# A change to a kernel

A Trainium2 kernel in raw Bass. Each change is traced through the code before it is run; then its result is given, and at the end why.

## The inputs

From the reference program:

~~~python
kernel_name = 'mk_dlrm_tower_d1_rec_r8_51d1a9'
~~~

The reference program's inputs, by name, type and shape:

~~~text
dense_ctx: float32 [512, 16]
ids: int32 [512, 8]
tbl_0: float32 [1250, 1024]
tbl_1: float32 [1250, 1024]
tbl_2: float32 [1250, 1024]
tbl_3: float32 [1250, 1024]
tbl_4: float32 [12500, 1024]
tbl_5: float32 [1250, 1024]
tbl_6: float32 [1250, 1024]
tbl_7: float32 [1250, 1024]
W_top1: float32 [1040, 512]
b_top1: float32 [512]
W_top2: float32 [512, 256]
b_top2: float32 [256]
W_top3: float32 [256, 1]
L0_rec_Wn1: float32 [1024, 1024]
L0_rec_bn1: float32 [1024]
L0_rec_Wn2: float32 [1024, 1024]
L0_rec_bn2: float32 [1024]
L0_rec_Wa1: float32 [2048, 1024]
L0_rec_ba1: float32 [1024]
L0_rec_Wa2: float32 [1024, 1024]
L0_rec_ba2: float32 [1024]
L0_rec_Wo1: float32 [2048, 1024]
L0_rec_bo1: float32 [1024]
L0_rec_Wo2: float32 [1024, 1024]
L0_rec_bo2: float32 [1024]
L0_rec_not_idx: int32 [2]
L0_rec_and_pairs: int32 [2, 2]
L0_rec_or_pairs: int32 [1, 2]
~~~

## The kernel

This version passes the check below.

~~~python
from contextlib import ExitStack
import concourse.bass as bass
from concourse import mybir
ALU = mybir.AluOpType
ACT = mybir.ActivationFunctionType
AX = mybir.AxisListType
F32 = mybir.dt.float32
F32R = mybir.dt.float32r
I32 = mybir.dt.int32
P = 128
B = 512
H = 1024
KT = H // P
BT = B // P
NF = 8
NSLOT = 8
NPAIR = 3
NQ = 4
QUAD = P // NQ
QW = H // NQ
NG = B // QUAD
GU = NG // KT
UW = GU * QUAD
BH = B // 2
MB, TB = 4, 4
WR = 4
RR = 2
D1, D2 = 512, 256
KD = 16 + 1
WARM_UP = 56
S_N1, S_N2, S_PAIR, S_L2, S_T1, S_T2, S_T3 = 0, 16, 32, 80, 88, 92, 94
C_N2, C_PAIR, C_L2, C_T1, C_T2 = 16, 24, 72, 88, 92
N_CHUNK = 93
U_REST, U_SLOT = 16, 24
V_N1, V_N2, V_A1, V_A2, V_O1, V_O2, V_T2, V_W3 = 0, 8, 16, 24, 32, 40, 48, 50
NV = 52
A0_FROM = 8
REST_AT = {**{g: 1 for g in range(4, 8)}, **{g: 2 + g % 2 for g in range(8, 16)}, 16: 3, 17: 3, 18: 2}
REST_TR = (11, 14, 17, 20)
REST_RING = 3
REST_STEPS, _n = {}, 0
for _g in sorted(REST_AT):
    REST_STEPS[_g] = range(_n, _n + REST_AT[_g])
    _n += REST_AT[_g]
def not_chunk_ahead(g):
    if g < C_N2:
        return g + 3
    u = g % 8
    if u in (0, 5, 6, 7):
        return C_N2 + (g - S_N2) // 8 * 4 + (u - 1 if u else 3)
    return None
def program(nc, table, ids, fields, chunks, vectors, dense, w_dense, out, offsets):
    V = table.shape[0]
    chunk_rows = chunks.rearrange("c p n -> (c p) n")
    quarter_rows = table.rearrange("v (q c) -> (v q) c", q=NQ)
    with ExitStack() as ctx:
        base = (nc.sbuf_base + 63) // 64 * 64
        used = [base]
        def place(name, shape, dt, at=None):
            size = 4
            for n in shape[1:]:
                size *= n
            if at is None:
                at = used[0]
                used[0] += (size + 31) // 32 * 32
            return nc.alloc_sbuf_tensor_at(name, shape, dt, offset=at)
        SPLIT = 2 * KT * B * 4
        area = [used[0] + i * SPLIT for i in range(4)]
        used[0] += 4 * SPLIT
        at_a, at_b, at_c, at_d = area
        xs = [place("x0_split", [P, 2, KT, B], F32R, at_a), place("x1_split", [P, 2, KT, B], F32R, at_b)]
        us = [place("u0_split", [P, 2, KT, B], F32R, at_c), place("u1_split", [P, 2, KT, B], F32R, at_d)]
        not_out = place("not_out", [P, 2, KT, B], F32, at_a)
        slot_split = [place("slot_even", [P, 2, KT, B], F32R, at_b), place("slot_odd", [P, 2, KT, B], F32R, at_c)]
        or_split = place("or_split", [P, 2, KT, B], F32R, at_a)
        and_split = place("and_split", [P, 2, KT, B], F32R, at_b)
        z_split = place("z_split", [P, 2, KT, B], F32R, at_c)
        rows1 = place("rows_input1", [P, NG, KT, QUAD], F32, at_d)
        partial = place("partial", [P, KT, B], F32, at_d)
        and_sum = place("and_sum", [P, KT, B], F32, at_d + SPLIT // 2)
        h1_split = place("h1_split", [P, 2, D1 // P, B], F32R, at_d)
        top2_split = place("top2_split", [P, 2, KT * P], F32R, at_a)
        h2 = place("h2", [P, D2 // P, B], F32, at_d + SPLIT // 2)
        y = place("y", [P, BT], F32, at_d + SPLIT // 2 + D2 // P * B * 4)
        at_rows = used[0]
        rows0 = place("rows_input0", [P, BT, H], F32)
        rest_ring = place("rest_ring", [P, REST_RING, H], F32, at_rows)
        rest_acc = place("rest_acc", [P, H], F32, at_rows + REST_RING * H * 4)
        slot_rows = place("slot_rows", [P, NG, KT, QUAD], F32, at_rows)
        dense_raw = place("dense_raw", [KD, B + D1], F32, at_rows)
        dense_split = place("dense_split", [3 * QUAD, B + D1], F32R, at_rows + (B + D1) * 4)
        z_add = place("z_add", [P, KT, B], F32)
        rest_sum = z_add[:, :, B - P:]
        w_raw = place("w_raw", [P, RR, KT * P], F32)
        w_split = place("w_split", [P, WR, 2, KT * P], F32R)
        ident = place("ident", [P, P], F32)
        vec = place("vec", [P, NV], F32)
        z_bias = place("z_bias", [P, KT], F32)
        ids_sb = place("ids_sb", [P, BT, NF], I32)
        fields_i = place("fields_i", [P, NSLOT], I32)
        fields_f = place("fields_f", [P, NSLOT], F32)
        field_no = place("field_no", [P, NF], F32)
        offs = place("offs", [P, NF], F32)
        row_no = place("row_no", [P, BT, NF], F32)
        onehot = place("onehot", [P, NSLOT, NF], F32)
        picked = place("picked", [P, BT, NF], F32)
        row0 = place("row0", [P, BT], F32)
        row0_idx = place("row0_idx", [P, BT], I32)
        quad_no = place("quad_no", [P, 1], F32)
        picked1 = place("picked1", [P, NG, NF], F32)
        row1 = place("row1", [P, NG], F32)
        row1_idx = place("row1_idx", [P, NG], I32)
        ids_q = place("ids_q", [P, NG, NF], I32)
        row_q = place("row_q", [P, NG, NF], F32)
        picked_q = place("picked_q", [P, 2 * NPAIR, NG, NF], F32, at_d + SPLIT // 2)
        slot_row = place("slot_row", [P, 2 * NPAIR, NG], F32)
        slot_idx = place("slot_idx", [P, 2 * NPAIR, NG], I32)
        past_end = place("past_end", [P, 1], F32)
        is_t0 = place("is_t0", [P, NSLOT], F32)
        is_t1 = place("is_t1", [P, NSLOT], F32)
        which_t = place("which_t", [P, NSLOT], I32)
        w_sel = place("w_sel", [P, NSLOT], F32)
        w_emb = place("w_emb", [P, NSLOT], F32)
        paired = place("paired", [P, NF], F32)
        notted = place("notted", [P, NF], F32)
        remain = place("remain", [P, NF], F32)
        w_row = place("w_row", [P, NF], F32)
        rest_row = place("rest_row", [P, BT, NF], F32)
        rest_idx = place("rest_idx", [P, BT, NF], I32)
        w_not = place("w_not", [P, 2, NF], F32)
        w_t = place("w_t", [P, 2], F32)
        not_same = place("not_same", [P, 1], F32)
        n_rest = place("n_rest", [P, 1], F32)
        inv_count = place("inv_count", [P, 1], F32)
        nc.sbuf_tensor("fence", [P, used[0] - nc.sbuf_base], mybir.dt.uint8).__enter__()
        acc = [ctx.enter_context(nc.psum_tensor(f"acc{i}", [P, B], F32)) for i in range(MB)]
        tps = [ctx.enter_context(nc.psum_tensor(f"tps{i}", [P, BT, P], F32)) for i in range(TB)]
        def sem(name):
            return ctx.enter_context(nc.semaphore(name))
        ids_in = sem("ids_in")
        vec_in = sem("vec_in")
        dense_in = sem("dense_in")
        raw_in = [sem(f"raw_in{i}") for i in range(RR)]
        w_hi = sem("w_hi")
        w_lo = sem("w_lo")
        consts_set = sem("consts_set")
        prep = sem("prep")
        idx_set = sem("idx_set")
        quads_in = sem("quads_in")
        rows_in = [sem(f"rows_in{t}") for t in range(BT)]
        slot_in = [sem(f"slot_in{n}") for n in range(KT)]
        tp_done = sem("tp_done")
        selected = sem("selected")
        rest_in = [sem(f"rest_in{r}") for r in range(REST_RING)]
        rest_summed = sem("rest_summed")
        tr_done = sem("tr_done")
        rest_tr = sem("rest_tr")
        tr_free = [sem(f"tr_free{i}") for i in range(TB)]
        op_hi = sem("op_hi")
        mm_done = sem("mm_done")
        acc_free = [sem(f"acc_free{i}") for i in range(MB)]
        hid_hi = sem("hid_hi")
        t_added = sem("t_added")
        pair_in = sem("pair_in")
        and_hi = sem("and_hi")
        and_lo = sem("and_lo")
        or_hi = sem("or_hi")
        z_fin = sem("z_fin")
        z_in = sem("z_in")
        z_hi = sem("z_hi")
        dense_zero = sem("dense_zero")
        dense_hi = sem("dense_hi")
        dense_lo = sem("dense_lo")
        h1_hi = sem("h1_hi")
        y_set = sem("y_set")
        stored = sem("stored")
        def bank_of(h):
            return tps[h % TB][:].rearrange("p t b -> p (t b)")
        def input0_unit(n, part):
            b, m = divmod(n, TB)
            return xs[0][:, part, 2 * m:2 * m + 2, b * BH:(b + 1) * BH], bank_of(n).rearrange("p (k b) -> p k b", k=2)
        def unit_of(s, h, part):
            if s == 0:
                return slot_split[0][:, part, h, :], bank_of(h)
            dst = xs[1] if s < 0 else slot_split[s % 2]
            return dst[:, part, :, h * UW:(h + 1) * UW], bank_of(h).rearrange("p (k b) -> p k b", k=KT)
        block = ctx.enter_context(nc.Block())
        @block.sync
        def _(sp):
            sp.dma_start(ids_sb[:], ids.rearrange("(t p) f -> p t f", p=P)).then_inc(ids_in, 16)
            sp.dma_start(fields_i[:], fields.partition_broadcast(P)).then_inc(ids_in, 16)
            def load(chunk, c, r, first=False):
                if not first:
                    sp.wait_ge(w_lo, c - 1)
                sp.dma_start(w_raw[:, r, :], chunk_rows[bass.ds(chunk * P, P), :]).then_inc(raw_in[r], 16)
            load(0, 0, 0, first=True)
            for q in range(NQ):
                sp.dma_start(ids_q[q * QUAD:(q + 1) * QUAD], ids.rearrange("(g r) f -> r g f", r=QUAD)).then_inc(quads_in, 16)
            load(1, 1, 1, first=True)
            sp.dma_start(vec[:], vectors).then_inc(vec_in, 16)
            with sp.Fori(1, 20) as i:
                for r in range(RR):
                    load(i * 2 + r, i * 2 + r, r)
            with sp.Fori(20, 44) as i:
                for r in range(RR):
                    load(i * 2 + (r - 16), i * 2 + r, r)
            for c in range(C_T1, N_CHUNK):
                load(c - 16, c, c % RR)
            sp.wait_ge(y_set, 1)
            sp.dma_start(out.rearrange("(p t) o -> p (t o)", t=BT), y[:]).then_inc(stored, 16)
            sp.wait_ge(stored, 16)
        @block.gpsimd
        def _(pool):
            for f in range(NF):
                pool.memset(offs[:, f:f + 1], float(offsets[f]))
                pool.memset(field_no[:, f:f + 1], float(f))
            pool.memset(ident[:], 0.0).then_inc(consts_set, 1)
            pool.wait_ge(consts_set, 1)
            pool.affine_select(out=ident[:], in_=ident[:], compare_op=ALU.not_equal, fill=1.0, base=0,
                               pattern=[[-1, P]], channel_multiplier=1).then_inc(consts_set, 1)
            for q in range(NQ):
                pool.wait_ge(consts_set, 2 + q)
                pool.memset(quad_no[q * QUAD:(q + 1) * QUAD, :], float(q)).then_inc(consts_set, 1)
            def gather(dst, src, idx, landed):
                pool.indirect_dma_start(dst, None, src, bass.IndirectOffsetOnAxis(ap=idx, axis=0),
                                        bounds_check=src.shape[0] - 1, oob_is_err=False).then_inc(landed, 16)
            pool.wait_ge(idx_set, 1)
            for t in range(BT):
                gather(rows0[:, t, :], table, row0_idx[:, t:t + 1], rows_in[t])
            pool.wait_ge(idx_set, 2)
            for g in range(NG):
                gather(rows1[:, g].rearrange("p k c -> p (k c)"), quarter_rows, row1_idx[:, g:g + 1], slot_in[g // GU])
            pool.wait_ge(idx_set, 3)
            pool.wait_ge(tr_done, KT)
            for n in range(BT * NF):
                r = n % REST_RING
                if n >= REST_RING:
                    pool.wait_ge(rest_summed, n - REST_RING + 1)
                gather(rest_ring[:, r, :], table, rest_idx[:, n // NF, n % NF:n % NF + 1], rest_in[r])
            pool.wait_ge(idx_set, 4)
            pool.wait_ge(rest_tr, 2 * BT)
            for s in range(2 * NPAIR):
                for n in range(KT):
                    if s == 1:
                        pool.wait_ge(tp_done, 2 * KT)
                    elif s > 1:
                        pool.wait_ge(tp_done, s * KT + n + 1)
                    for g in range(GU * n, GU * (n + 1)):
                        gather(slot_rows[:, g].rearrange("p k c -> p (k c)"), quarter_rows,
                               slot_idx[:, s, g:g + 1], slot_in[n])
            pool.wait_ge(tp_done, (1 + 2 * NPAIR) * KT)
            pool.memset(dense_split[:].bitcast(F32), 0.0).then_inc(dense_zero, 1)
            pool.dma_start(dense_raw[:, 0:B], dense).then_inc(dense_in, 16)
            pool.dma_start(dense_raw[:, B:B + D1], w_dense).then_inc(dense_in, 16)
        @block.tensor
        def _(pe):
            def product(bank, w, x, k, wk, start, stop, cols=slice(0, B)):
                lhs = [w[:, p, wk * P:(wk + 1) * P] for p in range(2)]
                for n, (a, b) in enumerate(((0, 0), (0, 1), (1, 0))):
                    ins = pe.matmul(acc[bank][:, cols], lhs[a], x[:, b, k, cols], start=start and n == 0, stop=stop and n == 2)
                return ins
            w_place = [w_split[:, i] for i in range(WR)]
            def input0_blocks(n, half):
                b, m = divmod(n, TB)
                t = 2 * b + half
                for i in range(2):
                    k = 2 * m + i
                    ins = pe.transpose(tps[m][:, 2 * i + half, :], rows0[:, t, k * P:(k + 1) * P], ident[:])
                if half == 1:
                    ins.then_inc(tr_done, 1)
            def rest_units(t):
                pe.wait_ge(rest_summed, NF * (t + 1))
                for q in range(2):
                    n = U_REST + 2 * t + q
                    pe.wait_ge(tr_free[n % TB], n // TB)
                    for i in range(4):
                        ins = pe.transpose(tps[n % TB][:, i, :], rest_sum[:, 4 * q + i, :], ident[:])
                    ins.then_inc(rest_tr, 1)
            pe.wait_ge(consts_set, 2)
            for _ in range(WARM_UP):
                pe.transpose(tps[TB - 1][:, 0, :], ident[:], ident[:])
            for half in range(2):
                pe.wait_ge(rows_in[half], 16)
                for n in range(TB):
                    input0_blocks(n, half)
            for b in range(2):
                for m in range(TB):
                    if b == 0 and m >= 2:
                        for n in (2 * m, 2 * m + 1):
                            pe.wait_ge(tr_free[n % TB], 1)
                            for half in range(2):
                                if n == TB:
                                    pe.wait_ge(rows_in[2 + half], 16)
                                input0_blocks(n, half)
                    pe.wait_ge(tr_free[m], b + 1)
                    for g in range(2):
                        if b + m == 0:
                            pe.wait_ge(w_lo, g + 1)
                        for k in (2 * m, 2 * m + 1):
                            ins = product(g, w_place[g], xs[0], k, k, k == 0, k == KT - 1, slice(b * BH, (b + 1) * BH))
                        if b == 1 and m == TB - 1:
                            ins.then_inc(mm_done, 1)
            for g in range(2, S_N2):
                if g in REST_TR:
                    rest_units(REST_TR.index(g))
                pe.wait_ge(w_lo, g + 1)
                if g >= MB:
                    pe.wait_ge(acc_free[g % MB], g // MB)
                if g == KT:
                    pe.wait_ge(tr_free[TB - 1], U_REST // TB)
                for k in range(KT):
                    ins = product(g % MB, w_place[g % WR], xs[g // KT], k, k, k == 0, k == KT - 1)
                ins.then_inc(mm_done, 1)
            for g in range(16):
                f, c = g % 8 // 4, C_N2 + g // 8 * 4 + g % 4
                if S_N2 + g in REST_TR:
                    rest_units(REST_TR.index(S_N2 + g))
                pe.wait_ge(acc_free[MB - 1], 2 * (f + 1))
                pe.wait_ge(w_lo, c + 1)
                pe.wait_ge(acc_free[g % MB], (S_N2 + g) // MB)
                for k in range(KT):
                    ins = product(g % MB, w_place[c % WR], us[f], k, k, k == 0, k == KT - 1)
                ins.then_inc(mm_done, 1)
            def slot_steps(s, par):
                for h in range(KT):
                    pe.wait_ge(w_lo, s * KT + (C_PAIR + h + 1))
                    pe.wait_ge(acc_free[h % MB], s * 2 + (S_PAIR + h) // MB)
                    for k in range(KT):
                        if h == 0 and isinstance(s, int) and s == 0:
                            if k >= 5:
                                pe.wait_ge(tr_free[k % TB], (U_SLOT + k) // TB + 1)
                            elif k == 0:
                                pe.wait_ge(tr_free[0], (U_SLOT + 4) // TB + 1)
                        elif h == 0 and k == 0:
                            pe.wait_ge(tr_free[TB - 1], s * 2 + ((U_SLOT + KT - 1) // TB + 1))
                        ins = product(h % MB, w_place[(C_PAIR + h) % WR], slot_split[par], k, k, k == 0, k == KT - 1)
                    ins.then_inc(mm_done, 1)
            slot_steps(0, 0)
            slot_steps(1, 1)
            with pe.Fori(1, NPAIR) as i:
                slot_steps(i * 2, 0)
                slot_steps(i * 2 + 1, 1)
            with pe.Fori(0, 2) as hh:
                for u in range(4):
                    pe.wait_ge(acc_free[u], hh + S_L2 // 4)
                    for part, x in enumerate((and_split, or_split)):
                        w = 2 * u + part
                        pe.wait_ge(w_lo, hh * 8 + (C_L2 + w + 1))
                        for k in range(KT):
                            if part == 0 and k == 0:
                                pe.wait_ge(and_lo, KT)
                            if part == 1 and k in (0, KT - 1):
                                pe.wait_ge(acc_free[2 + k // (KT - 1)], S_L2 // MB)
                            ins = product(u, w_place[w % WR], x, k, k, part + k == 0, part == 1 and k == KT - 1)
                    ins.then_inc(mm_done, 1)
            for j in range(D1 // P):
                pe.wait_ge(w_lo, C_T1 + j + 1)
                pe.wait_ge(acc_free[j], (S_T1 + j) // 4)
                pe.wait_ge(acc_free[2], S_T1 // MB)
                for k in range(KT - 1):
                    product(j, w_place[j], z_split, k, k, k == 0, False)
            pe.wait_ge(dense_lo, 1)
            pe.wait_ge(acc_free[3], S_T1 // MB)
            for j in range(D1 // P):
                product(j, w_place[j], z_split, KT - 1, KT - 1, False, False)
                pe.matmul(acc[j][:], dense_split[:, B + j * P:B + (j + 1) * P], dense_split[:, 0:B],
                          start=False, stop=True).then_inc(mm_done, 1)
            K2 = D1 // P
            pe.wait_ge(w_lo, C_T2 + 1)
            for k in range(K2):
                pe.wait_ge(acc_free[k], S_T2 // MB)
                if k == 0:
                    pe.wait_ge(acc_free[1], S_T2 // MB)
                for j in range(D2 // P):
                    ins = product(j, top2_split[:], h1_split, k, j * K2 + k, k == 0, k == K2 - 1)
                    if k == K2 - 1:
                        ins.then_inc(mm_done, 1)
            pe.wait_ge(vec_in, 16)
            pe.wait_ge(acc_free[2], S_T3 // MB)
            for j in range(D2 // P):
                pe.wait_ge(acc_free[j], S_T2 // MB + 1)
            for t in range(BT):
                for k in range(D2 // P):
                    ins = pe.matmul(acc[2][:, t:t + 1], h2[:, k, :].rearrange("p (b t) -> p t b", t=BT)[:, t, :],
                                    vec[:, V_W3 + k:V_W3 + k + 1], start=k == 0, stop=k == D2 // P - 1)
            ins.then_inc(mm_done, 1)
        @block.scalar
        def _(act):
            def weights_hi(dst, rw, landed, steps):
                act.wait_ge(raw_in[rw], landed)
                if steps > 0:
                    act.wait_ge(mm_done, steps)
                act.copy(dst[:, 0, :], w_raw[:, rw, :]).then_inc(w_hi, 1)
            def chunk_hi(c, steps):
                weights_hi(w_split[:, c % WR], c % RR, 16 * (c // RR + 1), steps)
            def slot_chunk_hi(s, h):
                c = C_PAIR + h + 3
                weights_hi(w_split[:, c % WR], c % RR, s * 64 + 16 * (c // RR + 1), s * KT + (S_PAIR + h))
            def slot_operand_hi(s, h):
                if s < 0:
                    act.wait_ge(tp_done, h + 1)
                else:
                    act.wait_ge(selected, s * KT + h + 1)
                dst, bank = unit_of(s, h, 0)
                act.copy(dst, bank).then_inc(op_hi, 1)
            for c in range(2):
                chunk_hi(c, 0)
            for n in range(KT):
                if n == TB:
                    chunk_hi(2, 0)
                act.wait_ge(tr_done, n + 1)
                dst, bank = input0_unit(n, 0)
                act.copy(dst, bank).then_inc(op_hi, 1)
            act.wait_ge(vec_in, 16)
            def move_rest(t):
                for q in range(2):
                    n = U_REST + 2 * t + q
                    act.wait_ge(rest_tr, 2 * t + q + 1)
                    act.copy(z_add[:, 4 * q:4 * q + 4, t * P:(t + 1) * P], tps[n % TB][:]).then_inc(tr_free[n % TB], 1)
            for g in range(S_N2):
                f, j = divmod(g, KT)
                chunk_hi(not_chunk_ahead(g), g)
                if f == 0:
                    slot_operand_hi(-1, g)
                if g in REST_TR:
                    move_rest(REST_TR.index(g))
                act.wait_ge(mm_done, g + 1)
                bias = vec[:, V_N1 + j:V_N1 + j + 1]
                act.activation(us[f][:, 0, j, :], acc[g % MB][:], ACT.Relu, bias=bias)
                act.activation(acc[g % MB][:], acc[g % MB][:], ACT.Relu, bias=bias).then_inc(hid_hi, 1)
            for g in range(16):
                f, j = g % 8 // 4, g // 8 * 4 + g % 4
                c = not_chunk_ahead(S_N2 + g)
                if c is not None:
                    chunk_hi(c, S_N2 + g)
                if S_N2 + g in REST_TR:
                    move_rest(REST_TR.index(S_N2 + g))
                act.wait_ge(mm_done, S_N2 + g + 1)
                act.activation(not_out[:, f, j, :], acc[g % MB][:], ACT.Tanh,
                               bias=vec[:, V_N2 + j:V_N2 + j + 1]).then_inc(acc_free[g % MB], 1)
                if g >= A0_FROM:
                    slot_operand_hi(0, g - A0_FROM)
            def read_out(n):
                s, h = divmod(n, KT)
                if s % 2 == 0:
                    bias = vec[:, (V_A1, V_A1, V_O1)[s // 2] + h:][:, 0:1]
                    act.wait_ge(mm_done, S_PAIR + n + 1)
                    act.activation(partial[:, h, :], acc[h % MB][:], ACT.Identity, bias=bias).then_inc(acc_free[h % MB], 1)
                elif s == 1:
                    act.wait_ge(pair_in, h + 1)
                    act.activation(and_sum[:, h, :], acc[h % MB][:], ACT.Relu).then_inc(acc_free[h % MB], 1)
            for n in range(5 * KT):
                s, h = divmod(n, KT)
                slot_chunk_hi(s, h)
                if n > 0:
                    read_out(n - 1)
                slot_operand_hi(s + 1, h)
            read_out(5 * KT - 1)
            act.wait_ge(mm_done, S_PAIR + 5 * KT)
            act.wait_ge(acc_free[MB - 1], (S_PAIR + 4 * KT) // MB)
            for h in range(KT):
                if h < KT - 1:
                    slot_chunk_hi(5, h)
                act.copy(and_split[:, 0, h, :], and_sum[:, h, :]).then_inc(and_hi, 1)
                act.wait_ge(pair_in, 2 * KT + h + 1)
                act.activation(or_split[:, 0, h, :], acc[h % MB][:], ACT.Relu).then_inc(or_hi, 1)
            for j in range(KT):
                for c in (C_L2 + 2 + 2 * j, C_L2 + 3 + 2 * j):
                    chunk_hi(c, S_L2 + j)
                if j == 4:
                    act.wait_ge(dense_in, 32)
                    act.wait_ge(dense_zero, 1)
                    act.copy(dense_split[0:KD, :], dense_raw[:])
                    act.copy(dense_split[QUAD:QUAD + KD, 0:B], dense_raw[:, 0:B])
                    act.copy(dense_split[2 * QUAD:2 * QUAD + KD, B:], dense_raw[:, B:]).then_inc(dense_hi, 1)
                act.wait_ge(z_in, j + 1)
                act.copy(z_split[:, 0, j, :], acc[j % MB][:]).then_inc(z_hi, 1)
            for c in (C_T1 + 2, C_T1 + 3):
                chunk_hi(c, S_T1)
            weights_hi(top2_split[:], C_T2 % RR, 16 * (C_T2 // RR + 1), S_T1)
            for j in range(D1 // P):
                act.wait_ge(mm_done, S_T1 + j + 1)
                act.activation(h1_split[:, 0, j, :], acc[j][:], ACT.Relu).then_inc(h1_hi, 1)
            for j in range(D2 // P):
                act.wait_ge(mm_done, S_T2 + j + 1)
                act.activation(h2[:, j, :], acc[j][:], ACT.Relu,
                               bias=vec[:, V_T2 + j:V_T2 + j + 1]).then_inc(acc_free[j], 1)
        @block.vector
        def _(dve):
            links = [0]
            def link(ins):
                links[0] += 1
                ins.then_inc(prep, 1)
                dve.wait_ge(prep, links[0])
            dve.wait_ge(consts_set, 1)
            dve.wait_ge(ids_in, 32)
            dve.tensor_copy(fields_f[:], fields_i[:])
            link(dve.tensor_tensor(row_no[:], ids_sb[:], offs[:].unsqueeze(1).broadcast_to([P, BT, NF]), ALU.add))
            link(dve.tensor_tensor(onehot[:], fields_f[:].unsqueeze(2).broadcast_to([P, NSLOT, NF]),
                                   field_no[:].unsqueeze(1).broadcast_to([P, NSLOT, NF]), ALU.is_equal))
            link(dve.tensor_tensor(picked[:], onehot[:, 0:1, :].broadcast_to([P, BT, NF]), row_no[:], ALU.mult))
            link(dve.tensor_reduce(row0[:], picked[:], AX.X, ALU.add))
            dve.tensor_copy(row0_idx[:], row0[:]).then_inc(idx_set, 1)
            dve.wait_ge(quads_in, 16 * NQ)
            link(dve.tensor_tensor(row_q[:], ids_q[:], offs[:].unsqueeze(1).broadcast_to([P, NG, NF]), ALU.add))
            link(dve.tensor_tensor(picked1[:], onehot[:, 1:2, :].broadcast_to([P, NG, NF]), row_q[:], ALU.mult))
            link(dve.tensor_reduce(row1[:], picked1[:], AX.X, ALU.add))
            dve.wait_ge(consts_set, 2 + NQ)
            dve.tensor_scalar(row1_idx[:], row1[:], float(NQ), quad_no[:, 0:1], ALU.mult, ALU.add).then_inc(idx_set, 1)
            def lo_of_weights(dst, rw, made):
                dve.wait_ge(w_hi, made)
                dve.tensor_tensor(dst[:, 1, :], w_raw[:, rw, :], dst[:, 0, :].bitcast(F32), ALU.subtract).then_inc(w_lo, 1)
            def chunk_lo(c):
                lo_of_weights(w_split[:, c % WR], c % RR, c + 1)
            def slot_chunk_lo(s, h):
                c = C_PAIR + h + 3
                lo_of_weights(w_split[:, c % WR], c % RR, s * KT + (c + 1))
            for c in range(2):
                chunk_lo(c)
            for n in range(KT):
                if n == TB:
                    chunk_lo(2)
                dve.wait_ge(op_hi, n + 1)
                hi, bank = input0_unit(n, 0)
                dve.tensor_tensor(input0_unit(n, 1)[0], bank, hi.bitcast(F32), ALU.subtract).then_inc(tr_free[n % TB], 1)
            dve.tensor_reduce(paired[:], onehot[:, 2:NSLOT, :].rearrange("p s f -> p f s"), AX.X, ALU.max)
            link(dve.tensor_tensor(notted[:], onehot[:, 0, :], onehot[:, 1, :], ALU.max))
            link(dve.tensor_scalar(remain[:], paired[:], -1.0, 1.0, ALU.mult, ALU.add))
            link(dve.tensor_tensor(w_row[:], remain[:], notted[:], ALU.is_gt))
            link(dve.tensor_scalar(rest_row[:].rearrange("p t f -> p f t"),
                                   w_row[:].unsqueeze(2).broadcast_to([P, NF, BT]), -float(V), float(V), ALU.mult, ALU.add))
            dve.tensor_tensor(rest_idx[:], rest_row[:], row_no[:], ALU.add).then_inc(idx_set, 1)
            pairs = (P, 2 * NPAIR, NG)
            link(dve.tensor_tensor(picked_q[:], onehot[:, 2:].unsqueeze(2).broadcast_to([*pairs, NF]),
                                   row_q[:].unsqueeze(1).broadcast_to([*pairs, NF]), ALU.mult))
            dve.tensor_reduce(slot_row[:], picked_q[:], AX.X, ALU.add)
            dve.tensor_scalar(past_end[:], quad_no[:], float(NQ * (V - 1)), None, ALU.add)
            dve.tensor_scalar(is_t0[:], fields_f[:], fields_f[:, 0:1], None, ALU.is_equal)
            dve.tensor_scalar(is_t1[:], fields_f[:], fields_f[:, 1:2], None, ALU.is_equal)
            link(dve.tensor_scalar(which_t[:], fields_f[:], fields_f[:, 1:2], None, ALU.is_equal))
            link(dve.tensor_tensor(w_sel[:], is_t0[:], is_t1[:], ALU.max))
            link(dve.tensor_scalar(w_emb[:], w_sel[:], -1.0, 1.0, ALU.mult, ALU.add))
            link(dve.scalar_tensor_tensor(out=slot_row[:], in0=slot_row[:], scalar=float(1 - V),
                                          in1=w_emb[:, 2:].unsqueeze(2).broadcast_to(pairs), op0=ALU.add, op1=ALU.mult))
            dve.tensor_scalar(slot_idx[:], slot_row[:], float(NQ), past_end[:, 0:1], ALU.mult, ALU.add).then_inc(idx_set, 1)
            dve.tensor_reduce(n_rest[:], remain[:], AX.X, ALU.add)
            dve.tensor_scalar(not_same[:], is_t0[:, 1:2], -1.0, 1.0, ALU.mult, ALU.add)
            link(dve.tensor_tensor(w_not[:], onehot[:, 0:2, :], remain[:].unsqueeze(1).broadcast_to([P, 2, NF]), ALU.mult))
            link(dve.tensor_reduce(w_t[:], w_not[:], AX.X, ALU.add))
            dve.tensor_scalar(w_t[:, 1:2], w_t[:, 1:2], not_same[:, 0:1], None, ALU.mult)
            link(dve.tensor_scalar(n_rest[:], n_rest[:], float(NPAIR), None, ALU.add))
            link(dve.reciprocal(inv_count[:], n_rest[:]))
            dve.wait_ge(vec_in, 16)
            link(dve.scalar_tensor_tensor(out=z_bias[:], in0=vec[:, V_A2:V_A2 + KT], scalar=2.0,
                                          in1=vec[:, V_O2:V_O2 + KT], op0=ALU.mult, op1=ALU.add))
            link(dve.tensor_scalar(z_bias[:], z_bias[:], inv_count[:, 0:1], None, ALU.mult))
            def rest_sums(g):
                for n in REST_STEPS.get(g, ()):
                    t, fld = divmod(n, NF)
                    row, w = rest_ring[:, n % REST_RING, :], w_row[:, fld:fld + 1]
                    dve.wait_ge(rest_in[n % REST_RING], 16 * (n // REST_RING + 1))
                    if n > 0:
                        dve.wait_ge(rest_summed, n)
                    if fld == 0:
                        ins = dve.tensor_scalar(rest_acc[:], row, w, None, ALU.mult)
                    elif fld < NF - 1:
                        ins = dve.scalar_tensor_tensor(out=rest_acc[:], in0=row, scalar=w, in1=rest_acc[:],
                                                       op0=ALU.mult, op1=ALU.add)
                    else:
                        if t >= 1:
                            dve.wait_ge(rest_tr, 2 * t)
                        for q in range(NQ):
                            part = slice(q * QW, (q + 1) * QW)
                            ins = dve.scalar_tensor_tensor(
                                out=rest_sum[:, :, q * QUAD:(q + 1) * QUAD],
                                in0=row[:, part].rearrange("p (k c) -> p k c", k=KT), scalar=w,
                                in1=rest_acc[:, part].rearrange("p (k c) -> p k c", k=KT), op0=ALU.mult, op1=ALU.add)
                    ins.then_inc(rest_summed, 1)
            def transpose(s, h):
                dve.wait_ge(tr_free[h % TB], (U_SLOT + s * KT + h if s >= 0 else KT + h) // TB)
                if s == 0:
                    for n in range(KT if h == 0 else 0):
                        dve.wait_ge(slot_in[n], 16 * GU * 2)
                    src, dst = slot_rows[:, :, h, :], bank_of(h).rearrange("p (g r) -> p g r", g=NG)
                else:
                    dve.wait_ge(slot_in[h], 16 * GU * (s + 2))
                    src = (rows1 if s < 0 else slot_rows)[:, h * GU:(h + 1) * GU]
                    dst = bank_of(h).rearrange("p (k g r) -> p g k r", k=KT, g=GU)
                dve.transpose(dst, src).then_inc(tp_done, 1)
            def select(s, h):
                dve.wait_ge(tp_done, (s + 1) * KT + h + 1)
                bank = unit_of(s, h, 0)[1]
                blocks = not_out[:].rearrange("p m k b -> p (m k) b")
                if s == 0:
                    bank, result = bank.unsqueeze(1), blocks[:, bass.ds(which[s] * KT + h, 1), :]
                else:
                    result = blocks[:, bass.ds(which[s] * KT, KT), h * UW:(h + 1) * UW]
                dve.scalar_tensor_tensor(out=bank, in0=result, scalar=w_sel[:, 2 + s:3 + s], in1=bank,
                                         op0=ALU.mult, op1=ALU.add).then_inc(selected, 1)
            def slot_operand_lo(s, h):
                dve.wait_ge(op_hi, (s + 2) * KT + h + 1)
                hi, bank = unit_of(s, h, 0)
                dve.tensor_tensor(unit_of(s, h, 1)[0], bank, hi.bitcast(F32), ALU.subtract).then_inc(tr_free[h % TB], 1)
            for g in range(S_N2):
                f, j = divmod(g, KT)
                if f == 0:
                    transpose(-1, g)
                chunk_lo(not_chunk_ahead(g))
                if f == 0:
                    slot_operand_lo(-1, g)
                rest_sums(g)
                dve.wait_ge(hid_hi, g + 1)
                dve.tensor_tensor(us[f][:, 1, j, :], acc[g % MB][:], us[f][:, 0, j, :].bitcast(F32), ALU.subtract)\
                    .then_inc(acc_free[g % MB], 1)
            which = [dve.value_load(which_t[0:1, 2 + s:3 + s], min_val=0, max_val=1) for s in range(2 * NPAIR)]
            for g in range(16):
                c = not_chunk_ahead(S_N2 + g)
                if c is not None:
                    chunk_lo(c)
                rest_sums(S_N2 + g)
                if g >= A0_FROM:
                    h = g - A0_FROM
                    if h == 0:
                        for n in range(TB):
                            transpose(0, n)
                    last = S_N2 + h // 4 * 8 + 4 + h % 4
                    dve.wait_ge(acc_free[last % MB], last // MB + 1)
                    select(0, h)
                    slot_operand_lo(0, h)
                    if h < TB:
                        transpose(0, h + TB)
            def add_not_result(f, j):
                if j == 0 and f == 1:
                    dve.wait_ge(t_added, KT)
                dve.scalar_tensor_tensor(out=z_add[:, j, :], in0=not_out[:, f, j, :], scalar=w_t[:, f:f + 1],
                                         in1=z_add[:, j, :], op0=ALU.mult, op1=ALU.add).then_inc(t_added, 1)
            def add_partial(s, h):
                dve.wait_ge(mm_done, s * KT + (S_PAIR + h + 1))
                dve.wait_ge(acc_free[h % MB], s * 2 + ((S_PAIR - KT + h) // MB + 1))
                dve.tensor_tensor(acc[h % MB][:], acc[h % MB][:], partial[:, h, :], ALU.add).then_inc(pair_in, 1)
            def finish_pair(n):
                s, h = divmod(n, KT)
                if s % 2 == 1:
                    add_partial(s, h)
                if s == 3:
                    dve.wait_ge(acc_free[h % MB], (S_PAIR + KT + h) // MB + 1)
                    dve.wait_ge(pair_in, KT + h + 1)
                    dve.scalar_tensor_tensor(out=and_sum[:, h, :], in0=acc[h % MB][:], scalar=0.0,
                                             in1=and_sum[:, h, :], op0=ALU.max, op1=ALU.add)\
                        .then_inc(acc_free[h % MB], 1)
            transpose(1, 0)
            select(1, 0)
            for n in range(5 * KT):
                s, h = divmod(n, KT)
                if n > 0:
                    finish_pair(n - 1)
                slot_chunk_lo(s, h)
                if n < 5 * KT - 1:
                    transpose(*divmod(n + KT + 1, KT))
                slot_operand_lo(s + 1, h)
                if s in (0, 2):
                    add_not_result(s // 2, h)
                if n < 5 * KT - 1:
                    select(*divmod(n + KT + 1, KT))
            for h in range(KT):
                if h < KT - 1:
                    slot_chunk_lo(5, h)
                dve.wait_ge(and_hi, h + 1)
                dve.tensor_tensor(and_split[:, 1, h, :], and_sum[:, h, :], and_split[:, 0, h, :].bitcast(F32),
                                  ALU.subtract).then_inc(and_lo, 1)
                dve.wait_ge(t_added, 2 * KT)
                dve.tensor_scalar(z_add[:, h, :], z_add[:, h, :], inv_count[:, 0:1], z_bias[:, h:h + 1],
                                  ALU.mult, ALU.add).then_inc(z_fin, 1)
                add_partial(5, h)
                dve.wait_ge(or_hi, h + 1)
                dve.scalar_tensor_tensor(out=or_split[:, 1, h, :], in0=acc[h % MB][:], scalar=0.0,
                                         in1=or_split[:, 0, h, :].bitcast(F32), op0=ALU.max, op1=ALU.subtract)\
                    .then_inc(acc_free[h % MB], 1)
            for j in range(KT):
                for c in (C_L2 + 2 + 2 * j, C_L2 + 3 + 2 * j):
                    chunk_lo(c)
                if j == 4:
                    dve.wait_ge(dense_hi, 1)
                    hi = dense_split[0:KD, :].bitcast(F32)
                    dve.tensor_tensor(dense_split[2 * QUAD:2 * QUAD + KD, 0:B], dense_raw[:, 0:B], hi[:, 0:B], ALU.subtract)
                    dve.tensor_tensor(dense_split[QUAD:QUAD + KD, B:], dense_raw[:, B:], hi[:, B:], ALU.subtract)\
                        .then_inc(dense_lo, 1)
                dve.wait_ge(z_fin, j + 1)
                dve.wait_ge(mm_done, S_L2 + j + 1)
                dve.scalar_tensor_tensor(out=acc[j % MB][:], in0=acc[j % MB][:], scalar=inv_count[:, 0:1],
                                         in1=z_add[:, j, :], op0=ALU.mult, op1=ALU.add).then_inc(z_in, 1)
                dve.wait_ge(z_hi, j + 1)
                dve.tensor_tensor(z_split[:, 1, j, :], acc[j % MB][:], z_split[:, 0, j, :].bitcast(F32),
                                  ALU.subtract).then_inc(acc_free[j % MB], 1)
            for c in (C_T1 + 2, C_T1 + 3):
                chunk_lo(c)
            lo_of_weights(top2_split[:], C_T2 % RR, C_T2 + 1)
            for j in range(D1 // P):
                dve.wait_ge(h1_hi, j + 1)
                dve.scalar_tensor_tensor(out=h1_split[:, 1, j, :], in0=acc[j][:], scalar=0.0,
                                         in1=h1_split[:, 0, j, :].bitcast(F32), op0=ALU.max, op1=ALU.subtract)\
                    .then_inc(acc_free[j], 1)
            dve.wait_ge(mm_done, S_T3 + 1)
            dve.tensor_copy(y[:], acc[2][:, 0:BT]).then_inc(y_set, 1)
def kernel(**inputs):
    import numpy as np
    import concourse.bacc as bacc
    from concourse.bass_utils import run_bass_kernel_spmd
    def chunked(w):
        k, n = w.shape
        return w.reshape(k // P, P, n // P, P).transpose(2, 1, 0, 3).reshape(n // P, P, k)
    def columns(v):
        return v.reshape(-1, P).T
    def embedding_order(w, axis=0):
        shape = list(w.shape)
        w = w.reshape(shape[:axis] + [NQ, KT, QUAD] + shape[axis + 1:]).swapaxes(axis, axis + 1)
        return w.reshape(shape)
    a = {n: np.asarray(v) for n, v in inputs.items()}
    tables = [a[f"tbl_{f}"] for f in range(NF)]
    sizes = [t.shape[0] for t in tables]
    offsets = [sum(sizes[:f]) for f in range(NF)]
    r = {n: a["L0_rec_" + n] for n in ("Wn1", "bn1", "Wn2", "bn2", "Wa1", "ba1", "Wa2", "ba2", "Wo1", "bo1", "Wo2", "bo2")}
    for n in ("Wn2", "Wa2", "Wo2"):
        r[n] = embedding_order(r[n], 1)
    for n in ("bn2", "ba2", "bo2"):
        r[n] = embedding_order(r[n])
    second = np.stack([chunked(r["Wa2"]), chunked(r["Wo2"])], axis=1).reshape(2 * KT, P, H)
    top2 = chunked(a["W_top2"])
    chunks = np.concatenate([
        chunked(r["Wn1"]), chunked(embedding_order(r["Wn1"])), chunked(r["Wn2"]),
        *(chunked(embedding_order(w)) for w in (r["Wa1"][:H], r["Wa1"][H:], r["Wo1"][:H], r["Wo1"][H:])),
        second, chunked(embedding_order(a["W_top1"][:H])), top2.transpose(1, 0, 2).reshape(1, P, H)])
    vectors = np.concatenate([columns(v) for v in (
        r["bn1"], r["bn2"], r["ba1"], r["ba2"], r["bo1"], r["bo2"], a["b_top2"], a["W_top3"][:, 0])], axis=1)
    fields = np.concatenate([a["L0_rec_not_idx"], a["L0_rec_and_pairs"].reshape(-1), a["L0_rec_or_pairs"].reshape(-1)])
    arrays = {
        "table": np.concatenate([*tables, np.zeros((1, H), tables[0].dtype)]),
        "ids": a["ids"], "fields": fields, "chunks": chunks, "vectors": vectors,
        "dense": np.concatenate([a["dense_ctx"].T, np.ones((1, B), a["dense_ctx"].dtype)]),
        "w_dense": np.concatenate([a["W_top1"][H:], a["b_top1"][None]]),
    }
    nc = bacc.Bacc("TRN2", target_bir_lowering=False, num_devices=1)
    arrays = {n: np.ascontiguousarray(v) for n, v in arrays.items()}
    args = [nc.dram_tensor(n, v.shape, mybir.dt.from_np(v.dtype), kind="ExternalInput").ap() for n, v in arrays.items()]
    out = nc.dram_tensor("out", (B, 1), F32, kind="ExternalOutput").ap()
    program(nc, *args, out, offsets)
    return run_bass_kernel_spmd(nc, [arrays], core_ids=[0]).results[0]["out"]
~~~

## The check

Each version is built for the chip and then run in the instruction-level simulator with its race detector on. The run must end, and the outputs must be finite and agree with the reference within bounds. A version can fail by a data race, a semaphore race, a deadlock, NaN or inf, wrong values, a read of memory that it has not written, or a refusal by the build. The simulator fills memory that was never written with NaN and refuses most reads of bytes that still belong to an earlier tile.

## Change 1, to the kernel above

~~~diff
--- before.py
+++ after.py
@@ -27,16 +27,16 @@
 RR = 2
 D1, D2 = 512, 256
 KD = 16 + 1
-WARM_UP = 56
+WARM_UP = 42
 S_N1, S_N2, S_PAIR, S_L2, S_T1, S_T2, S_T3 = 0, 16, 32, 80, 88, 92, 94
 C_N2, C_PAIR, C_L2, C_T1, C_T2 = 16, 24, 72, 88, 92
 N_CHUNK = 93
-U_REST, U_SLOT = 16, 24
+U_SLOT = 2 * KT
 V_N1, V_N2, V_A1, V_A2, V_O1, V_O2, V_T2, V_W3 = 0, 8, 16, 24, 32, 40, 48, 50
 NV = 52
 A0_FROM = 8
 REST_AT = {**{g: 1 for g in range(4, 8)}, **{g: 2 + g % 2 for g in range(8, 16)}, 16: 3, 17: 3, 18: 2}
-REST_TR = (11, 14, 17, 20)
+REST_MOVE = (10, 13, 16, 19)
 REST_RING = 3
 REST_STEPS, _n = {}, 0
 for _g in sorted(REST_AT):
@@ -89,8 +89,7 @@
         slot_rows = place("slot_rows", [P, NG, KT, QUAD], F32, at_rows)
         dense_raw = place("dense_raw", [KD, B + D1], F32, at_rows)
         dense_split = place("dense_split", [3 * QUAD, B + D1], F32R, at_rows + (B + D1) * 4)
-        z_add = place("z_add", [P, KT, B], F32)
-        rest_sum = z_add[:, :, B - P:]
+        z_add = place("z_add", [P, NG, KT, QUAD], F32)
         w_raw = place("w_raw", [P, RR, KT * P], F32)
         w_split = place("w_split", [P, WR, 2, KT * P], F32R)
         ident = place("ident", [P, P], F32)
@@ -154,7 +153,8 @@
         rest_in = [sem(f"rest_in{r}") for r in range(REST_RING)]
         rest_summed = sem("rest_summed")
         tr_done = sem("tr_done")
-        rest_tr = sem("rest_tr")
+        rest_tp = sem("rest_tp")
+        rest_moved = sem("rest_moved")
         tr_free = [sem(f"tr_free{i}") for i in range(TB)]
         op_hi = sem("op_hi")
         mm_done = sem("mm_done")
@@ -174,6 +174,14 @@
         h1_hi = sem("h1_hi")
         y_set = sem("y_set")
         stored = sem("stored")
+        def rest_stage(t):
+            if t < BT - 1:
+                return z_add[:, NG - NQ:].rearrange("p g k r -> p (g k r)")
+            return rest_ring[:, (BT * NF - 2) % REST_RING, :]
+        def z_block(j):
+            return z_add[:, :, j, :]
+        def by_groups(ap):
+            return ap.rearrange("p (g r) -> p g r", g=NG)
         def bank_of(h):
             return tps[h % TB][:].rearrange("p t b -> p (t b)")
         def input0_unit(n, part):
@@ -238,7 +246,7 @@
                     pool.wait_ge(rest_summed, n - REST_RING + 1)
                 gather(rest_ring[:, r, :], table, rest_idx[:, n // NF, n % NF:n % NF + 1], rest_in[r])
             pool.wait_ge(idx_set, 4)
-            pool.wait_ge(rest_tr, 2 * BT)
+            pool.wait_ge(rest_moved, 16 * NQ * BT)
             for s in range(2 * NPAIR):
                 for n in range(KT):
                     if s == 1:
@@ -268,14 +276,6 @@
                     ins = pe.transpose(tps[m][:, 2 * i + half, :], rows0[:, t, k * P:(k + 1) * P], ident[:])
                 if half == 1:
                     ins.then_inc(tr_done, 1)
-            def rest_units(t):
-                pe.wait_ge(rest_summed, NF * (t + 1))
-                for q in range(2):
-                    n = U_REST + 2 * t + q
-                    pe.wait_ge(tr_free[n % TB], n // TB)
-                    for i in range(4):
-                        ins = pe.transpose(tps[n % TB][:, i, :], rest_sum[:, 4 * q + i, :], ident[:])
-                    ins.then_inc(rest_tr, 1)
             pe.wait_ge(consts_set, 2)
             for _ in range(WARM_UP):
                 pe.transpose(tps[TB - 1][:, 0, :], ident[:], ident[:])
@@ -301,20 +301,16 @@
                         if b == 1 and m == TB - 1:
                             ins.then_inc(mm_done, 1)
             for g in range(2, S_N2):
-                if g in REST_TR:
-                    rest_units(REST_TR.index(g))
                 pe.wait_ge(w_lo, g + 1)
                 if g >= MB:
                     pe.wait_ge(acc_free[g % MB], g // MB)
                 if g == KT:
-                    pe.wait_ge(tr_free[TB - 1], U_REST // TB)
+                    pe.wait_ge(tr_free[TB - 1], U_SLOT // TB)
                 for k in range(KT):
                     ins = product(g % MB, w_place[g % WR], xs[g // KT], k, k, k == 0, k == KT - 1)
                 ins.then_inc(mm_done, 1)
             for g in range(16):
                 f, c = g % 8 // 4, C_N2 + g // 8 * 4 + g % 4
-                if S_N2 + g in REST_TR:
-                    rest_units(REST_TR.index(S_N2 + g))
                 pe.wait_ge(acc_free[MB - 1], 2 * (f + 1))
                 pe.wait_ge(w_lo, c + 1)
                 pe.wait_ge(acc_free[g % MB], (S_N2 + g) // MB)
@@ -413,17 +409,17 @@
                 act.copy(dst, bank).then_inc(op_hi, 1)
             act.wait_ge(vec_in, 16)
             def move_rest(t):
-                for q in range(2):
-                    n = U_REST + 2 * t + q
-                    act.wait_ge(rest_tr, 2 * t + q + 1)
-                    act.copy(z_add[:, 4 * q:4 * q + 4, t * P:(t + 1) * P], tps[n % TB][:]).then_inc(tr_free[n % TB], 1)
+                act.wait_ge(rest_tp, t + 1)
+                for g in range(NQ):
+                    act.dma_start(z_add[:, NQ * t + g].rearrange("(q c) k r -> c q (k r)", q=NQ),
+                                  rest_stage(t)[g * QUAD:(g + 1) * QUAD, :].rearrange("c (q x) -> c q x", q=NQ)).then_inc(rest_moved, 16)
             for g in range(S_N2):
                 f, j = divmod(g, KT)
                 chunk_hi(not_chunk_ahead(g), g)
                 if f == 0:
                     slot_operand_hi(-1, g)
-                if g in REST_TR:
-                    move_rest(REST_TR.index(g))
+                if g in REST_MOVE:
+                    move_rest(REST_MOVE.index(g))
                 act.wait_ge(mm_done, g + 1)
                 bias = vec[:, V_N1 + j:V_N1 + j + 1]
                 act.activation(us[f][:, 0, j, :], acc[g % MB][:], ACT.Relu, bias=bias)
@@ -433,8 +429,8 @@
                 c = not_chunk_ahead(S_N2 + g)
                 if c is not None:
                     chunk_hi(c, S_N2 + g)
-                if S_N2 + g in REST_TR:
-                    move_rest(REST_TR.index(S_N2 + g))
+                if S_N2 + g in REST_MOVE:
+                    move_rest(REST_MOVE.index(S_N2 + g))
                 act.wait_ge(mm_done, S_N2 + g + 1)
                 act.activation(not_out[:, f, j, :], acc[g % MB][:], ACT.Tanh,
                                bias=vec[:, V_N2 + j:V_N2 + j + 1]).then_inc(acc_free[g % MB], 1)
@@ -563,19 +559,15 @@
                         dve.wait_ge(rest_summed, n)
                     if fld == 0:
                         ins = dve.tensor_scalar(rest_acc[:], row, w, None, ALU.mult)
-                    elif fld < NF - 1:
+                    else:
                         ins = dve.scalar_tensor_tensor(out=rest_acc[:], in0=row, scalar=w, in1=rest_acc[:],
                                                        op0=ALU.mult, op1=ALU.add)
-                    else:
+                    ins.then_inc(rest_summed, 1)
+                    if fld == NF - 1:
+                        dve.wait_ge(rest_summed, n + 1)
                         if t >= 1:
-                            dve.wait_ge(rest_tr, 2 * t)
-                        for q in range(NQ):
-                            part = slice(q * QW, (q + 1) * QW)
-                            ins = dve.scalar_tensor_tensor(
-                                out=rest_sum[:, :, q * QUAD:(q + 1) * QUAD],
-                                in0=row[:, part].rearrange("p (k c) -> p k c", k=KT), scalar=w,
-                                in1=rest_acc[:, part].rearrange("p (k c) -> p k c", k=KT), op0=ALU.mult, op1=ALU.add)
-                    ins.then_inc(rest_summed, 1)
+                            dve.wait_ge(rest_moved, 16 * NQ * t)
+                        dve.transpose(rest_stage(t), rest_acc[:]).then_inc(rest_tp, 1)
             def transpose(s, h):
                 dve.wait_ge(tr_free[h % TB], (U_SLOT + s * KT + h if s >= 0 else KT + h) // TB)
                 if s == 0:
@@ -630,10 +622,12 @@
                     if h < TB:
                         transpose(0, h + TB)
             def add_not_result(f, j):
+                if j == 0 and f == 0:
+                    dve.wait_ge(rest_moved, 16 * NQ * BT)
                 if j == 0 and f == 1:
                     dve.wait_ge(t_added, KT)
-                dve.scalar_tensor_tensor(out=z_add[:, j, :], in0=not_out[:, f, j, :], scalar=w_t[:, f:f + 1],
-                                         in1=z_add[:, j, :], op0=ALU.mult, op1=ALU.add).then_inc(t_added, 1)
+                dve.scalar_tensor_tensor(out=z_block(j), in0=by_groups(not_out[:, f, j, :]), scalar=w_t[:, f:f + 1],
+                                         in1=z_block(j), op0=ALU.mult, op1=ALU.add).then_inc(t_added, 1)
             def add_partial(s, h):
                 dve.wait_ge(mm_done, s * KT + (S_PAIR + h + 1))
                 dve.wait_ge(acc_free[h % MB], s * 2 + ((S_PAIR - KT + h) // MB + 1))
@@ -669,7 +663,7 @@
                 dve.tensor_tensor(and_split[:, 1, h, :], and_sum[:, h, :], and_split[:, 0, h, :].bitcast(F32),
                                   ALU.subtract).then_inc(and_lo, 1)
                 dve.wait_ge(t_added, 2 * KT)
-                dve.tensor_scalar(z_add[:, h, :], z_add[:, h, :], inv_count[:, 0:1], z_bias[:, h:h + 1],
+                dve.tensor_scalar(z_block(h), z_block(h), inv_count[:, 0:1], z_bias[:, h:h + 1],
                                   ALU.mult, ALU.add).then_inc(z_fin, 1)
                 add_partial(5, h)
                 dve.wait_ge(or_hi, h + 1)
@@ -687,8 +681,8 @@
                         .then_inc(dense_lo, 1)
                 dve.wait_ge(z_fin, j + 1)
                 dve.wait_ge(mm_done, S_L2 + j + 1)
-                dve.scalar_tensor_tensor(out=acc[j % MB][:], in0=acc[j % MB][:], scalar=inv_count[:, 0:1],
-                                         in1=z_add[:, j, :], op0=ALU.mult, op1=ALU.add).then_inc(z_in, 1)
+                bank = by_groups(acc[j % MB][:])
+                dve.scalar_tensor_tensor(out=bank, in0=bank, scalar=inv_count[:, 0:1], in1=z_block(j), op0=ALU.mult, op1=ALU.add).then_inc(z_in, 1)
                 dve.wait_ge(z_hi, j + 1)
                 dve.tensor_tensor(z_split[:, 1, j, :], acc[j % MB][:], z_split[:, 0, j, :].bitcast(F32),
                                   ALU.subtract).then_inc(acc_free[j % MB], 1)
~~~

### Trace

1. The hunks, in order.
 - Constants: WARM_UP goes 56→42, U_REST is dropped, U_SLOT goes 24→16, and REST_TR becomes REST_MOVE (10, 13, 16, 19).
 - `z_add` becomes [P, 16, 8, 32], and `rest_sum` goes.
 - Semaphore `rest_tr` is replaced by `rest_tp` and `rest_moved`.
 - Helpers `rest_stage`, `z_block` and `by_groups` are new.
 - Pool waits `rest_moved` 256 before the slot gathers.
 - PE loses `rest_units` and its two calls, and its wait on tps bank 3 at g == KT is respelled.
 - ACT's `move_rest` becomes four DMAs per t, at the REST_MOVE steps.
 - DVE's last field sums in place, then transposes `rest_acc` into the stage.
 - `add_not_result`, the z scaling and `z_in` use grouped views, with one new wait on `rest_moved`.

2. tps counts. Input 0 gives two `tr_free` increments per bank and slot -1 gives two more, so four per bank. `transpose(0, 0)` waits (16+0)//4 = 4. `transpose(0, 4)` waits 5, which slot 0's first unit on bank 0 supplies. The last one, s=5 h=7, waits (16+40+7)//4 = 15. Bank 3 then has 4 + 2·5 + 1 = 15. PE at g == 8 waits 16//4 = 4 on bank 3, the old number. In slot 0, k=5 waits 21//4+1 = 6 on bank 1, and k=0 waits 6 on bank 0. For s=1, bank 3 must reach 2+23//4+1 = 8, which is slot 1's second unit. All counts match the removal of ACT's two increments per bank.

3. Warm-up. The loop only writes tps[3] before `input0_blocks` overwrites it on the same in-order PE queue. 42 carries no count that another engine reads.

4. Steps of the rest sums. REST_AT puts n=7 at g=9, n=15 at g=12, n=23 at g=15 and n=31 at g=18. ACT's moves at 10, 13, 16 and 19 each wait `rest_tp` t+1. DVE at g=9 needs pool gathers, `w_hi` up to 13 and hid_hi up to 9, none of which lies behind ACT's step 10. DVE before t=1 waits `rest_moved` 64, issued by ACT at step 10. Before t=2 it waits 128 from step 13, and before t=3 192 from step 16. No cycle forms.

5. Can a wait on `rest_moved` be met by a mixture of DMAs? The Trainium skill's DMA page warns that two DMAs sharing a semaphore can fill each other's counts. Here the waits are 64, 128, 192 and 256, each the full total issued so far. Tile t's DMAs cannot issue before `rest_tp` t+1, which follows DVE's wait for 64·t. Each wait therefore needs every increment then issued.

6. Staging memory. For t=0..2 the stage is z_add groups 12..15, which is 4·8·32 = 1024 elements per partition, the width of `rest_acc`. The moves write groups 0..3, 4..7 and 8..11, disjoint from it. For t=3 the destination is groups 12..15, so the stage is ring slot 30 % 3 = 0. The t=2 reads of the old stage finish before 192. Slot 0's last gather is n=30, and its last reader is done by `rest_summed` 32, which DVE waits for. No gather n=33 exists.

7. Does a slot gather overwrite `rest_acc` or ring slot 0 early? `slot_rows` covers ring and accumulator (12 + 4 KiB). Pool waits `rest_moved` 256, which lies behind all four transposes and all sixteen DMAs. Closed.

8. At g=9, n=7's transpose reads `rest_acc` and n=8's `tensor_scalar` overwrites it with no wait on `rest_tp`. This is a write after a read on one strict-FIFO engine. The next op does not start until the pipe empties, and the skill's DRAIN warning concerns reading what was just written. n=8 reads only ring slot 2 and `w_row`. The true read after write, stt into transpose, has `dve.wait_ge(rest_summed, n + 1)`. Closed.

9. Values. The block transpose gives stage[32g+c, 256q+32k+r] = rest_acc[32g+r, 256q+32k+c]. `embedding_order` puts original feature 256q+32k+c at block k, partition 32q+c. The DMA pairs source [c, q, (k r)] of rows 32g.. with destination partition 32q+c, group 4t+g. Batch is 128t+32g+r, which equals 32·group+r. As views they agree. For example t=1, g=2, q=3, c=5 goes to partition 101, group 6.

10. The destination view: `rearrange("(q c) k r -> c q (k r)", q=NQ)` has dim 0 as c with one partition per step, and dim 1 as q with 32 partitions per step. The skill's DMA page says a non-leading SBUF dim that steps whole partitions builds and runs, but the chip mis-addresses it. Only a destination walked through a shape register is exempt, and nothing printed shows which form is generated. On silicon this is a real hazard: partitions 32..127 of z_add could stay unwritten by these moves. The SBUF page contrasts this with flat `partition * row + element` indexing, under which q moves to another partition. The check here is a build plus a simulator, and that page says the pattern is not refused at build. Which reading the simulator takes is not stated. Under the flat reading the values of step 9 hold. This stays open as the main risk.

11. Consumers. `z_block(j)` is [P, 16, 32] with step 256 between groups, and `by_groups` of `not_out` and of the accumulator is also [P, 16, 32]. `in0` and `out` are in one PSUM bank, and `in1` and the scalar are in SBUF, so one PSUM tensor input, fp32. `z_split` reads the flat bank, whose column is 32g+r. The first z_add consumer waits `rest_moved` 256. f=1 waits `t_added` 8, scaling waits 16, and `z_in` waits `z_fin`. All ordered.

12. Lost waits. PE no longer waits on `rest_summed`, but it reads none of those bytes. `not_out`, slot and us areas are still guarded by `mm_done` and `acc_free`. z_add's size is unchanged at 16 KiB per partition. The semaphores grow by one. The new DMAs are plain fp32 copies on the ACT queue, which is HWDGE, with no cast.

13. Weighing. Counts, lifetimes, staging and arithmetic all close. The riskiest new access is the DMA destination with q stepping partitions in dim 1. Its values are right if it is walked as the flat pattern written, and `rest_moved` 256 guards every later read. If it is walked as the chip does, z_add is wrong or unwritten. The forecast leans to a pass, with that one place carrying nearly all of the doubt.

Verdict before the run: it passes the check (chance of passing: 60 in 100).

### Result

The version was refused by the build.

~~~text
AssertionError: Cannot rearrange SBTensorHandle or PSumTensorHandle across different partitions
  line 740, in kernel: program(nc, *args, out, offsets)
  line 383, in program: @block.scalar
  line 422, in _: move_rest(REST_MOVE.index(g))
  line 414, in move_rest: act.dma_start(z_add[:, NQ * t + g].rearrange("(q c) k r -> c q (k r)", q=NQ),
~~~

## Trying a fix

Step 10 singled out this destination. At t=0, g=0 the view `"(q c) k r -> c q (k r)"` splits z_add's 128 partitions into q=4 by c=32, the refused rearrangement across partitions. A repair needs one DMA per quadrant, with partitions only in dim 0, and all three rest_moved totals raised to match.

~~~diff
--- before.py
+++ after.py
@@ -247,5 +247,5 @@
                 gather(rest_ring[:, r, :], table, rest_idx[:, n // NF, n % NF:n % NF + 1], rest_in[r])
             pool.wait_ge(idx_set, 4)
-            pool.wait_ge(rest_moved, 16 * NQ * BT)
+            pool.wait_ge(rest_moved, 16 * NQ * NQ * BT)
             for s in range(2 * NPAIR):
                 for n in range(KT):
@@ -412,6 +412,7 @@
                 act.wait_ge(rest_tp, t + 1)
                 for g in range(NQ):
-                    act.dma_start(z_add[:, NQ * t + g].rearrange("(q c) k r -> c q (k r)", q=NQ),
-                                  rest_stage(t)[g * QUAD:(g + 1) * QUAD, :].rearrange("c (q x) -> c q x", q=NQ)).then_inc(rest_moved, 16)
+                    for q in range(NQ):
+                        act.dma_start(z_add[q * QUAD:(q + 1) * QUAD, NQ * t + g].rearrange("c k r -> c (k r)"),
+                                      rest_stage(t)[g * QUAD:(g + 1) * QUAD, q * QW:(q + 1) * QW]).then_inc(rest_moved, 16)
             for g in range(S_N2):
                 f, j = divmod(g, KT)
@@ -567,5 +568,5 @@
                         dve.wait_ge(rest_summed, n + 1)
                         if t >= 1:
-                            dve.wait_ge(rest_moved, 16 * NQ * t)
+                            dve.wait_ge(rest_moved, 16 * NQ * NQ * t)
                         dve.transpose(rest_stage(t), rest_acc[:]).then_inc(rest_tp, 1)
             def transpose(s, h):
@@ -624,5 +625,5 @@
             def add_not_result(f, j):
                 if j == 0 and f == 0:
-                    dve.wait_ge(rest_moved, 16 * NQ * BT)
+                    dve.wait_ge(rest_moved, 16 * NQ * NQ * BT)
                 if j == 0 and f == 1:
                     dve.wait_ge(t_added, KT)
~~~

Each copy moves 32 partitions by 256 floats, with both partition ranges plain slices, so nothing crosses partitions in a later dimension. Sixteen copies per t give 256 increments; the waits become 256, 512, 768 and 1024, each the full total then issued. The pairing of features and batch is unchanged. The remaining risks are the semaphore's larger count, twice step 8's unwaited overwrite of `rest_acc`, or a fault in the transpose that the build had not reached; a pass is likelier. Chance of passing: 83 in 100.

The patched version failed with a data race.

~~~text
RaceCondition: Single-core race (core 0)
WRITE(rest_acc_68) without proper synchronization with prior op READ(rest_acc_68) which is DVE instruction #90, but this WRITE is only synchronized with DVE instructions through #89.
Prior Instruction I-3905 : DVE StreamTranspose wait:S[rest_summed]>=8 out=[dt.float32@z_add_72_set+3072:[[4096, 128], [1, 1024]]] in=[dt.float32@rest_acc_68_set:[[1024, 128], [1, 1024]]]  update:S[rest_tp]++1
Current Instruction I-3908 : DVE TensorScalarPtr wait:S[rest_summed]>=8 out=[dt.float32@rest_acc_68_set:[[1024, 128], [1, 1024]]] in=[dt.float32@rest_ring_67_set+2048:[[3072, 128], [1, 1024]], dt.float32@w_row_106_set:[[8, 128], [1, 1]]] op0=AluOpType.mult reverse0=False op1=AluOpType.bypass reverse1=False apply_transpose=False is_tensor_scalar_addr=False is_scalar_tensor_tensor=False is_tensor_tensor_scan=False negate_second_output=False  update:S[rest_summed]++1
~~~

### A second try, on top of the first

The first fault is gone: the build accepts the quadrant copies, and the race it hid now shows. The transpose at t=0 reads `rest_acc` as DVE instruction #90 and increments `rest_tp`; the next field-0 `tensor_scalar`, n=8, overwrites all 1024 columns. Both wait only for `rest_summed` 8, which the n=7 sum supplies before the transpose, so the overwrite is synchronized through #89. Change 1 added that read without a wait behind it, and step 8 closed the case wrongly on FIFO order. The same slip follows t=1 and t=2, at n=16 and n=24. A repair must hold each field-0 write until `rest_tp` reaches t. The `fld == 0` branch is the place, since it alone starts a new accumulation and covers all three.

~~~diff
--- before.py
+++ after.py
@@ -560,4 +560,6 @@
                         dve.wait_ge(rest_summed, n)
                     if fld == 0:
+                        if t > 0:
+                            dve.wait_ge(rest_tp, t)
                         ins = dve.tensor_scalar(rest_acc[:], row, w, None, ALU.mult)
                     else:
~~~

At n=8, 16 and 24 the wait asks for `rest_tp` 1, 2 and 3, each supplied by a transpose already issued on the same queue, so no cycle arises. The following transpose comes after the wait, so no count can be mixed. Later slot gathers over `rest_acc` already lie behind `rest_moved` 1024. What remains is a fault further on, in the stage reuse, the grouped z views or the transposed values; those orders and pairings close on paper. Chance of passing: 88 in 100.

The patched version passed the check.

The build accepts the quadrant copies, and with the `rest_tp` wait the race is gone and the values agree; the patched version was not run on a chip. The race report shows a missing wait, not a wrong value. The patches cure both faults for the check and keep the change, giving up four copies per t for sixteen and any overlap of a transpose with the next field-0 write. That wait could also stand right after the transpose. Against the first forecast's "twice step 8's unwaited overwrite": it occurs three times, at n=8, 16 and 24. The second try's "Both wait only for `rest_summed` 8" leaves out that the n=8 write also waits for `rest_in[2]`, which does not order it after the transpose.

## Why change 1 failed

The deciding rule comes from the message: an `SBTensorHandle` or `PSumTensorHandle` may not be rearranged across different partitions. The Trainium skill's DMA page takes a DMA's partitions from dim 0 alone, a likely ground for it. Before the change, PE transposes and ACT copies filled `z_add` through views with the partitions first and whole.

The second fault has its own rule: the checker wants a wait or an explicit drain between a transpose's read and a later overwrite of the same bytes, even on one engine. Before the change, the last reader of `rest_acc` was the final field's sum, which carried the `rest_summed` increment that the next field-0 write awaited.

On a chip. The build refuses this version, so no program exists and nothing reaches a chip.

The trace in hindsight. Step 10 found the line, then took from the DMA page that the build lets such a pattern through and asked only how the simulator would walk it. Whether `rearrange` itself accepts a split of the partition dim of an SBUF tensor was never asked. The kernel's other rearranged SBUF views, which leave the partition dim first and unsplit, show the odd case. Step 13 then leaned to a pass with that place open, and its claim that all lifetimes close was false because of step 8.

Step 8 closed too easily. It relied on the next Vector op not starting until the pipe empties, but the Trainium skill's VectorE page adds that an op that is not held starts earlier. The second run reported just that pair. Asking which semaphore the last reader increments would have exposed the gap: the transpose raises `rest_tp`, and no DVE line waited for it. The `tr_free` counts of step 2 hold; the `rest_moved` totals of steps 4 and 5 hold for four copies per t and grow fourfold with sixteen.

To carry over. When a change gives a DMA a rearranged SBUF view, check that the partition dim stays first and unsplit, though a plain slice of it is allowed; a split such as `(q c) -> c q` is refused here, and one DMA per partition block needs every completion count multiplied to match. When a change adds a new last reader of a reused buffer, make the next write wait for a count that can be reached only after that read, such as the reader's own increment, even on the same engine.
